# A change to a kernel

A Trainium2 kernel in raw Bass. Each change is traced through the code before it is run; then its result is given, and at the end why.

## The inputs

From the reference program:

~~~python
kernel_name = 'mk_prb_d1_jaxref_r8_723c67'
~~~

The reference program's inputs, by name, type and shape:

~~~text
L0_attn_x: float32 [8, 512, 128]
L0_attn_ln_g: float32 [128]
L0_attn_ln_b: float32 [128]
L0_attn_w_qkv: float32 [128, 384]
L0_attn_b_qkv: float32 [384]
L0_attn_w_rel: float32 [8, 16]
L0_attn_w_out: float32 [128, 128]
L0_attn_b_out: float32 [128]
L0_ffn_W_r: float32 [128, 128]
L0_ffn_W_k: float32 [128, 128]
L0_ffn_W_v: float32 [128, 128]
L0_ffn_mu_r: float32 [128]
L0_ffn_mu_k: float32 [128]
~~~

## The kernel

This version passes the check below.

~~~python
from contextlib import ExitStack
import numpy as np
import concourse.bass as bass
from concourse import mybir
B, T, C, H, HD = 8, 512, 128, 16, 8
P = 128
TB = T // P
G = H // 4
STEPS = G * TB
LEAD = 6
HALF = 64
H2 = H // 2
Q_PARTS = (0, 1, 0)
K_PARTS = (0, 0, 1)
NPROD = len(Q_PARTS)
KREL = NPROD * HD
KMAX = 2 * KREL
KROWS = KMAX + 2
SCORE_HEADS = (0, 2, 1, 3)
MAX_HEADS = (1, 3, 0, 2)
VW = 32
WARM_UP = 10
AV_AFTER = {"first": 2, "middle": 1, "last": 2}
RING = 16
EARLY = 4
EPS = 1e-5
SCALE = HD ** -0.5
W_Q, W_K, W_V, W_R, W_KF, W_VF, W_O = range(7)
C_G, C_B, C_BQ, C_BK, C_MUR, C_MUK = range(6)
PLAN = {
    0: [("xaT", "next"), None, None],
    1: [("q", "next"), None, None],
    2: [("k", "next"), ("m1", "this"), None],
    4: [("xnT", "next"), ("inv", "prev"), None],
    5: [None, ("o0", "end"), None],
    6: [("r", "next"), ("m2", "this"), None],
    8: [("kf", "next"), None, None],
    9: [("v", "next"), ("o1", "end"), None],
    10: [("out", "prev"), ("m3", "this"), None],
    12: [("kv", "next"), None, None],
    13: [("o2", "end"), None, None],
    14: [None, ("m0", "next"), None],
}
def plan(kind, unit, place):
    use = PLAN.get(unit, [None] * 3)[place]
    return None if use is None or use[1] in {"first": ("prev", "end"), "middle": ("end",), "last": ("next",)}[kind] else use
def bank(tile):
    return 1 if tile == 4 * STEPS - 1 else tile % 3
def since_bank(tile):
    back = 1
    while bank((tile - back) % (4 * STEPS)) != bank(tile):
        back += 1
    return back
def rows_of(head, count):
    first = HALF * (head % 2)
    return slice(first, first + count)
def build(nc, x, weights, cols, rows, rel_in, k_rel, ident, out, scratch, rel_scratch, o_scratch, inv_scratch):
    fp32, fp32r, i32 = mybir.dt.float32, mybir.dt.float32r, mybir.dt.int32
    ALU, ACT, AX = mybir.AluOpType, mybir.ActivationFunctionType, mybir.AxisListType
    ctx = ExitStack()
    with ctx:
        def sb(name, shape, dt=fp32):
            return ctx.enter_context(nc.sbuf_tensor(name, shape, dt))
        def sem(name):
            return ctx.enter_context(nc.semaphore(name))
        w_sb = sb("w_sb", [P, 7, C])
        c_sb = sb("c_sb", [P, 6])
        table_in = sb("table_in", [P, 1])
        mu_rest = sb("mu_rest", [P, 2])
        row_sb = sb("row_sb", [P, 2, C])
        idf = sb("idf", [P, P])
        rel_sb = sb("rel_sb", [2 * HD, P + T])
        kr_sb = sb("kr_sb", [KROWS - KREL, T])
        x_all = sb("x_all", [P, B, TB, C])
        stats = sb("stats", [P, B, TB, 6])
        moments = sb("moments", [P, B * TB, 2])
        lnw = sb("lnw", [P, 2, B * TB])
        lny = sb("lny", [P, 2, B * TB])
        lnt = sb("lnt", [P, 2, B * TB])
        x_less_mean = sb("x_less_mean", [P, TB, C])
        xn_tok = sb("xn_tok", [P, TB, C])
        xa_tok = sb("xa_tok", [P, TB, C])
        xnT = sb("xnT", [P, 1 + T])
        xaT = sb("xaT", [P, T])
        rel_full = sb("rel_full", [P, T])
        rel_parts = sb("rel_parts", [P, 2, T], fp32r)
        full = [sb(f"full_{n}", [P, T]) for n in "qk"]
        parts = [sb(f"parts_{n}", [P, 2, T], fp32r) for n in "qk"]
        Q = sb("Q", [P, H2, T], fp32r)
        K = sb("K", [P, H2, T], fp32r)
        negmax = sb("negmax", [P, 2, 16])
        nm_rows = sb("nm_rows", [16, 2, 2, P], fp32r)
        v_stage = sb("v_stage", [P, TB, C])
        V = sb("V", [P, TB, H, VW])
        probs = sb("probs", [P, RING, T])
        o_raw = sb("o_raw", [P, T])
        rsum = sb("rsum", [P, 2, TB, 4])
        sums = sb("sums", [P, T // HD])
        inv = sb("inv", [P, T // HD])
        oC = sb("oC", [P, T])
        invC = sb("invC", [P, T])
        o_n = sb("o_n", [P, TB, C])
        oT = sb("oT", [P, T])
        mix_a = sb("mix_a", [P, T])
        mix_b = sb("mix_b", [P, T])
        xrT = sb("xrT", [P, T])
        xkT = sb("xkT", [P, T])
        th = sb("th", [P, TB, C])
        gate = sb("gate", [P, TB, C])
        relu = sb("relu", [P, T])
        kact = sb("kact", [P, T])
        kv_sb = sb("kv_sb", [P, TB, C])
        ffn = sb("ffn", [P, TB, C])
        xb = sb("xb", [P, TB, C])
        res_next = sb("res_next", [P, TB, C])
        res = sb("res", [P, TB, C])
        y_sb = sb("y_sb", [P, TB, C])
        max_ps = ctx.enter_context(nc.psum_tensor("max_ps", [P, 3, T], fp32))
        sc_ps = ctx.enter_context(nc.psum_tensor("sc_ps", [P, 3, T], fp32))
        av_ps = ctx.enter_context(nc.psum_tensor("av_ps", [P, T], fp32))
        sh_ps = ctx.enter_context(nc.psum_tensor("sh_ps", [P, T], fp32))
        sh_tok = sh_ps[:, :].rearrange("p (j c) -> p j c", j=TB)
        sh_heads = sh_ps[:, :].rearrange("p (j h w) -> p j h w", j=TB, w=VW)
        sh_m = sh_ps[0:16, 0:P]
        def product_of(n, b):
            return sc_ps[:, 0, :] if n == 1 and isinstance(b, int) and b == 0 else sh_ps[:, :]
        x_first_loaded = sem("x_first_loaded")
        x_early_loaded = sem("x_early_loaded")
        x_late_loaded = sem("x_late_loaded")
        cols_loaded = sem("cols_loaded")
        qk_weights_loaded = sem("qk_weights_loaded")
        weights_loaded = sem("weights_loaded")
        rel_loaded = sem("rel_loaded")
        rows_loaded = sem("rows_loaded")
        ident_loaded = sem("ident_loaded")
        kr_loaded = sem("kr_loaded")
        krel_loaded = [sem(f"krel{n}_loaded") for n in range(2)]
        rel_written = sem("rel_written")
        qrel_loaded = [sem(f"qrel{n}_loaded") for n in range(2)]
        scratch_written = [sem(f"scratch_{n}_written") for n in "qk"]
        slab_loaded = [sem(f"slab{g}_loaded") for g in range(G)]
        m_loaded = [sem(f"m{g}_loaded") for g in range(G)]
        y_stored = sem("y_stored")
        max_tile = sem("max_tile")
        score_tile = sem("score_tile")
        av_step = sem("av_step")
        xnT_made = sem("xnT_made")
        xaT_made = sem("xaT_made")
        q_made = sem("q_made")
        k_made = sem("k_made")
        v_made = sem("v_made")
        r_made = sem("r_made")
        kf_made = sem("kf_made")
        kv_made = sem("kv_made")
        m_made = sem("m_made")
        o_made = sem("o_made")
        onT_made = sem("onT_made")
        out_made = sem("out_made")
        rows_maxed = sem("rows_maxed")
        probs_ready = sem("probs_ready")
        small_ready = sem("small_ready")
        zeros_ready = sem("zeros_ready")
        stats_ready = sem("stats_ready")
        ln_chain = sem("ln_chain")
        later_stats = sem("later_stats")
        newton_chain = sem("newton_chain")
        less_mean = sem("less_mean")
        xn_ready = sem("xn_ready")
        xa_ready = sem("xa_ready")
        xnT_ready = sem("xnT_ready")
        xaT_ready = sem("xaT_ready")
        full_ready = [sem(f"full_{n}_ready") for n in "qk"]
        high_ready = [sem(f"high_{n}_ready") for n in "qk"]
        parts_ready = [sem(f"parts_{n}_ready") for n in "qk"]
        rel_made = sem("rel_made")
        rel_full_ready = sem("rel_full_ready")
        rel_high_ready = sem("rel_high_ready")
        rel_parts_ready = sem("rel_parts_ready")
        m_high = sem("m_high")
        m_low = sem("m_low")
        v_staged = sem("v_staged")
        v_ready = sem("v_ready")
        mix_chain = sem("mix_chain")
        xr_ready = sem("xr_ready")
        xk_ready = sem("xk_ready")
        th_ready = sem("th_ready")
        relu_ready = sem("relu_ready")
        gate_ready = sem("gate_ready")
        kact_ready = sem("kact_ready")
        xb_ready = sem("xb_ready")
        kv_read = sem("kv_read")
        ffn_ready = sem("ffn_ready")
        res_next_ready = sem("res_next_ready")
        res_ready = sem("res_ready")
        o_raw_ready = sem("o_raw_ready")
        rsum_ready = sem("rsum_ready")
        o_written = sem("o_written")
        sums_loaded = sem("sums_loaded")
        inv_ready = sem("inv_ready")
        inv_written = sem("inv_written")
        o_loaded = sem("o_loaded")
        o_n_ready = sem("o_n_ready")
        oT_ready = sem("oT_ready")
        y_ready = sem("y_ready")
        waited = sem("waited")
        block = ctx.enter_context(nc.Block())
        def bodies(eng, body):
            body("first", 0)
            with eng.Fori(1, B - 1) as b:
                body("middle", b)
            body("last", B - 1)
        def chain(eng, sem_, base):
            done = [base]
            def link(ins):
                ins.then_inc(sem_, 1)
                done[0] = done[0] + 1
                eng.wait_ge(sem_, done[0])
            return link
        def positive(v):
            return not isinstance(v, int) or v > 0
        def slab_loads(b):
            return 64 * (b + 1)
        def by_head(tensor):
            return tensor.rearrange("(p h r) t -> p r h t", p=2, r=KREL)
        def load_rows(eng, operand, base, tensor, heads, signal):
            for p in range(2):
                first = HALF * p + base
                eng.dma_start(operand[first:first + KREL, heads, :].bitcast(fp32),
                              by_head(tensor)[p, :, heads]).then_inc(signal, 16)
        def write_part(eng, tensor, src, of, part, signal):
            slots = [a for a, which in enumerate(of) if which == part]
            step = slots[1] - slots[0] if len(slots) > 1 else 1
            rows_of_part = tensor.rearrange("(c a) t -> c a t", a=NPROD)[:, slots[0]:slots[-1] + 1:step, :]
            eng.dma_start(rows_of_part, src[:, part:part + 1, :].bitcast(fp32).to_broadcast([P, len(slots), T])).then_inc(signal, 16)
        def settle(eng):
            eng.sem_inc(waited, 1)
        @block.sync
        def _(sp):
            def write_scratch(n):
                for part in range(2):
                    write_part(sp, scratch[n], parts[n], (Q_PARTS, K_PARTS)[n], part, scratch_written[n])
            def load_slab(g):
                for n, operand in enumerate((Q, K)):
                    load_rows(sp, operand, 0, scratch[n], slice(2 * g, 2 * g + 2), slab_loaded[g])
            def load_m(g, b):
                after = (b - 1) * 4 * STEPS + 16 * (g + 1)
                if positive(after):
                    sp.wait_ge(score_tile, after)
                    settle(sp)
                for p, ready in enumerate((m_high, m_low)):
                    sp.wait_ge(ready, 4 * b + g + 1)
                    settle(sp)
                    sp.dma_start(Q[KMAX + p::HALF, 2 * g:2 * g + 2, :].bitcast(fp32),
                                 nm_rows[:, g % 2, p, :].bitcast(fp32)).then_inc(m_loaded[g], 16)
            def slab(g, b):
                after = (b - 1) * 4 * STEPS + 16 * (g + 1)
                if positive(after):
                    sp.wait_ge(score_tile, after)
                    settle(sp)
                load_slab(g)
            raw = o_scratch.rearrange("(h w) t -> h w t", w=VW)
            def write_o(g, b):
                sp.wait_ge(o_raw_ready, 4 * b + g + 1)
                settle(sp)
                if g == 0 and positive(b):
                    sp.wait_ge(o_loaded, 32 * b)
                    settle(sp)
                sp.dma_start(o_scratch[P * g:P * (g + 1)], o_raw[:, :]).then_inc(o_written, 16)
            def load_sums(b):
                sp.wait_ge(o_written, 64 * (b + 1))
                settle(sp)
                if positive(b):
                    sp.wait_ge(inv_ready, b)
                    settle(sp)
                sp.dma_start(sums[:, :], raw[:, HD, :].rearrange("h (e t) -> h e t", e=HD)).then_inc(sums_loaded, 16)
            def write_inv(b):
                sp.wait_ge(inv_ready, b + 1)
                settle(sp)
                if positive(b):
                    sp.wait_ge(o_loaded, 32 * b)
                    settle(sp)
                sp.dma_start(inv_scratch.rearrange("h (e t) -> (h e) t", e=HD), inv[:, :]).then_inc(inv_written, 16)
            def load_o(b):
                sp.wait_ge(inv_written, 16 * (b + 1))
                settle(sp)
                if positive(b):
                    sp.wait_ge(oT_ready, b)
                    settle(sp)
                sp.dma_start(oC[:, :], raw[:, 0:HD, :]).then_inc(o_loaded, 16)
                sp.dma_start(invC[:, :], inv_scratch[:, None, :].to_broadcast([H, HD, T])).then_inc(o_loaded, 16)
            def store(b):
                sp.wait_ge(y_ready, b + 1)
                settle(sp)
                sp.dma_start(out[bass.ds(b, 1)].rearrange("o (j p) c -> p (o j) c", p=P), y_sb[:, :, :]).then_inc(y_stored, 16)
            sp.dma_start(x_all[:, 0], x[0].rearrange("(j p) c -> p j c", p=P)).then_inc(x_first_loaded, 16)
            sp.dma_start(rel_sb[:, :], rel_in).then_inc(rel_loaded, 16)
            sp.dma_start(idf[:, :], ident).then_inc(ident_loaded, 16)
            sp.dma_start(kr_sb[:, :], k_rel).then_inc(kr_loaded, 16)
            sp.dma_start(w_sb[:, 0:W_V, :], weights[:, 0:W_V, :]).then_inc(qk_weights_loaded, 16)
            sp.dma_start(x_all[:, 1:EARLY], x[1:EARLY].rearrange("b (j p) c -> p b j c", p=P)).then_inc(x_early_loaded, 16)
            def load_krel(hs, signal):
                for p in range(2):
                    first = HALF * p + KREL
                    sp.dma_start(K[first:first + KROWS - KREL, hs, :].bitcast(fp32),
                                 kr_sb[:, None, :].to_broadcast([KROWS - KREL, hs.stop - hs.start, T])).then_inc(signal, 16)
            first, others = slice(0, 2), slice(2, H2)
            sp.wait_ge(kr_loaded, 16)
            load_krel(first, krel_loaded[0])
            sp.wait_ge(rel_high_ready, 1)
            write_part(sp, rel_scratch, rel_parts, Q_PARTS, 0, rel_written)
            sp.wait_ge(rel_parts_ready, 1)
            write_part(sp, rel_scratch, rel_parts, Q_PARTS, 1, rel_written)
            sp.wait_ge(high_ready[0], 1)
            write_part(sp, scratch[0], parts[0], Q_PARTS, 0, scratch_written[0])
            sp.wait_ge(parts_ready[0], 1)
            write_part(sp, scratch[0], parts[0], Q_PARTS, 1, scratch_written[0])
            sp.dma_start(w_sb[:, W_V:, :], weights[:, W_V:, :]).then_inc(weights_loaded, 16)
            sp.wait_ge(rel_written, 32)
            load_rows(sp, Q, KREL, rel_scratch, first, qrel_loaded[0])
            sp.wait_ge(scratch_written[0], 32)
            load_rows(sp, Q, 0, scratch[0], first, slab_loaded[0])
            sp.wait_ge(scratch_written[1], 32)
            load_slab(1)
            load_krel(others, krel_loaded[1])
            load_rows(sp, Q, KREL, rel_scratch, others, qrel_loaded[1])
            load_slab(2)
            load_slab(3)
            load_m(0, 0)
            def body(kind, b):
                if kind != "first":
                    write_o(3, b - 1)
                    load_sums(b - 1)
                if kind == "last":
                    load_m(1, b)
                    write_inv(b - 1)
                    load_o(b - 1)
                    load_m(2, b)
                    store(b - 1)
                    load_m(3, b)
                    return
                for g in range(G):
                    sp.wait_ge(slab_loaded[g], slab_loads(b))
                    settle(sp)
                sp.wait_ge(parts_ready[0], b + 2)
                settle(sp)
                write_scratch(0)
                load_m(1, b)
                sp.wait_ge(parts_ready[1], b + 2)
                settle(sp)
                write_scratch(1)
                for n in range(2):
                    sp.wait_ge(scratch_written[n], 32 * (b + 2))
                    settle(sp)
                slab(0, b + 1)
                if kind != "first":
                    write_inv(b - 1)
                    load_o(b - 1)
                write_o(0, b)
                load_m(2, b)
                slab(1, b + 1)
                write_o(1, b)
                if kind != "first":
                    store(b - 1)
                load_m(3, b)
                slab(2, b + 1)
                write_o(2, b)
                load_m(0, b + 1)
                slab(3, b + 1)
            bodies(sp, body)
            store(B - 1)
            sp.wait_ge(y_stored, 16 * B)
        @block.tensor
        def _(pe):
            last_use = []
            def take_bank(name, b):
                if last_use:
                    before, of = last_use
                    count = of + 1
                    if before[0] == "m":
                        done, count = m_low, 4 * of + int(before[1]) + 1
                    elif before[0] == "o" and before[1].isdigit():
                        done, count = o_n_ready, int(before[1]) + 1
                    elif before in ("q", "k"):
                        n = "qk".index(before)
                        done, count = (full_ready[n], of) if positive(of) else (parts_ready[n], 1)
                    else:
                        done = {"xnT": xnT_ready, "xaT": xaT_ready, "v": v_staged, "r": th_ready, "kf": relu_ready,
                                "kv": kv_read, "onT": oT_ready, "out": y_ready}[before]
                    pe.wait_ge(done, count)
                last_use[:] = name, b
            def transposes(src, made, ready=None, base=0):
                for j in range(TB):
                    if ready is not None:
                        pe.wait_ge(ready, base + j + 1)
                    last = nc.tensor.transpose(sh_ps[:, j * P:(j + 1) * P], src[:, j * P:(j + 1) * P], idf[:, :])
                last.then_inc(made, 1)
            def by_token(lhs, w, made):
                for j in range(TB):
                    last = nc.tensor.matmul(sh_ps[:, j * P:(j + 1) * P], lhs[:, j * P:(j + 1) * P],
                                            w_sb[:, w, :], start=True, stop=True)
                last.then_inc(made, 1)
            def by_channel(w, rhs, made):
                nc.tensor.matmul(sh_ps[:, :], w_sb[:, w, :], rhs[:, :], start=True, stop=True).then_inc(made, 1)
            flat = "p j c -> p (j c)"
            def use(name, b):
                if name == "inv":
                    return
                take_bank(name, b)
                if name == "xnT":
                    transposes(xn_tok[:, :, :].rearrange(flat), xnT_made, xn_ready, 4 * b)
                elif name == "xaT":
                    transposes(xa_tok[:, :, :].rearrange(flat), xaT_made, xa_ready, 4 * b)
                elif name == "q":
                    pe.wait_ge(xaT_ready, b + 1)
                    by_channel(W_Q, xaT, q_made)
                elif name == "k":
                    by_channel(W_K, xaT, k_made)
                elif name == "v":
                    by_token(xaT, W_V, v_made)
                elif name == "r":
                    pe.wait_ge(xr_ready, b + 1)
                    by_token(xrT, W_R, r_made)
                elif name == "kf":
                    pe.wait_ge(xk_ready, b + 1)
                    by_channel(W_KF, xkT, kf_made)
                elif name == "kv":
                    pe.wait_ge(kact_ready, b + 1)
                    by_token(kact, W_VF, kv_made)
                elif name[0] == "m":
                    g = int(name[1])
                    pe.wait_ge(rows_maxed, b * 4 * STEPS + 16 * (g + 1))
                    nc.tensor.transpose(sh_m, negmax[:, g % 2, :], idf[:, :]).then_inc(m_made, 1)
                elif name == "onT":
                    pe.wait_ge(o_n_ready, 4)
                    transposes(o_n[:, :, :].rearrange(flat), onT_made)
                elif name == "out":
                    pe.wait_ge(oT_ready, b + 1)
                    by_token(oT, W_O, out_made)
                else:
                    pe.wait_ge(o_raw_ready, 4 * b + int(name[1]) + 1)
                    transposes(o_raw, o_made)
            def max_tile_of(tile, b):
                g, i = tile // 16, tile % 16 // 4
                head = 4 * g + MAX_HEADS[tile % 4]
                n = b * 4 * STEPS + tile
                if tile % 16 == 0:
                    pe.wait_ge(slab_loaded[g], slab_loads(b))
                    if isinstance(b, int) and b == 0 and g < 2:
                        pe.wait_ge(krel_loaded[g], 32)
                        pe.wait_ge(qrel_loaded[g], 32)
                free = n - since_bank(tile) + 1
                if positive(free):
                    pe.wait_ge(rows_maxed, free)
                part = rows_of(head, KMAX)
                nc.tensor.matmul(max_ps[:, bank(tile), :], Q[part, head // 2, i * P:(i + 1) * P], K[part, head // 2, :],
                                 start=True, stop=True).then_inc(max_tile, 1)
            def score_tile_of(s, b, i):
                g, kt = s // 4, s % 4
                n = b * 4 * STEPS + 4 * s + i
                if kt == 0 and i == 0:
                    pe.wait_ge(m_loaded[g], 32 * (b + 1))
                free = n - since_bank(4 * s + i) + 1
                if positive(free):
                    pe.wait_ge(probs_ready, free)
                head = 4 * g + SCORE_HEADS[i]
                part = rows_of(head, KROWS)
                nc.tensor.matmul(sc_ps[:, bank(4 * s + i), :], K[part, head // 2, kt * P:(kt + 1) * P], Q[part, head // 2, :],
                                 start=True, stop=True).then_inc(score_tile, 1)
            def av(s, b):
                g, kt = s // 4, s % 4
                pe.wait_ge(probs_ready, b * 4 * STEPS + 4 * s + 4)
                if kt == 0:
                    pe.wait_ge(v_ready, 4 * b + g + 1)
                    if positive(4 * b + g):
                        pe.wait_ge(o_raw_ready, 4 * b + g)
                for i, hg in enumerate(SCORE_HEADS):
                    last = nc.tensor.matmul(av_ps[VW * hg:VW * (hg + 1), :], V[:, kt, 4 * g + hg, :],
                                            probs[:, (4 * s + i) % RING, :], start=kt == 0, stop=kt == TB - 1)
                last.then_inc(av_step, 1)
            def keep_warm(count):
                for _ in range(count):
                    nc.tensor.transpose(av_ps[:, 0:P], idf[:, :], idf[:, :])
            pe.wait_ge(rel_loaded, 16)
            nc.tensor.matmul(sc_ps[:, 1, :], rel_sb[:, 0:P], rel_sb[:, P:], start=True, stop=True).then_inc(rel_made, 1)
            pe.wait_ge(ident_loaded, 16)
            keep_warm(WARM_UP)
            use("xaT", 0)
            keep_warm(4)
            pe.wait_ge(qk_weights_loaded, 16)
            use("q", 0)
            nc.tensor.matmul(sc_ps[:, 0, :], w_sb[:, W_K, :], xaT[:, :], start=True, stop=True).then_inc(k_made, 1)
            use("xnT", 0)
            keep_warm(52)
            pe.wait_ge(parts_ready[1], 1)
            pe.wait_ge(rel_full_ready, 1)
            pe.wait_ge(weights_loaded, 16)
            between = {2: "v", 6: "r", 10: "kf", 16: "m0", 20: "kv"}
            for t in range(4 * LEAD):
                max_tile_of(t, 0)
                if t in between:
                    use(between[t], 0)
            def body(kind, b):
                of = {"prev": b - 1, "this": b, "next": b + 1, "end": b}
                last_use[:] = ("kv" if kind == "first" else "m0"), b
                for s in range(STEPS):
                    for i in range(4):
                        ahead = 4 * (s + LEAD) + i
                        if ahead < 4 * STEPS:
                            max_tile_of(ahead, b)
                        elif kind != "last":
                            max_tile_of(ahead - 4 * STEPS, b + 1)
                        score_tile_of(s, b, i)
                        if i == AV_AFTER[kind] and s > 0:
                            av(s - 1, b)
                        elif i == AV_AFTER[kind] and kind != "first":
                            av(STEPS - 1, b - 1)
                        if i < 3 and plan(kind, s, i) is not None:
                            name, whose = plan(kind, s, i)
                            use(name, of[whose])
            bodies(pe, body)
            av(STEPS - 1, B - 1)
            for name in ("o3", "onT", "out"):
                use(name, B - 1)
        @block.scalar
        def _(act):
            def exp_tile(s, b, i):
                n = b * 4 * STEPS + 4 * s + i
                if i == 0:
                    before = b * STEPS + s - RING // 4 + 1
                    if positive(before):
                        act.wait_ge(av_step, before)
                act.wait_ge(score_tile, n + 1)
                nc.scalar.activation(probs[:, (4 * s + i) % RING, :], sc_ps[:, bank(4 * s + i), :], ACT.Exp,
                                     scale=SCALE).then_inc(probs_ready, 1)
            def read_av(s, b):
                act.wait_ge(av_step, b * STEPS + s + 1)
                n = 4 * b + s // 4
                if isinstance(b, int) and b == B - 1 and s >= 4:
                    act.wait_ge(o_made, s // 4)
                elif positive(n):
                    act.wait_ge(o_written, 16 * n)
                nc.scalar.copy(o_raw[:, :], av_ps[:, :]).then_inc(o_raw_ready, 1)
            def read_out(name, b):
                if name == "xnT":
                    act.wait_ge(xnT_made, b + 1)
                    if positive(b):
                        act.wait_ge(xk_ready, b)
                    ins, done = nc.scalar.copy(xnT[:, 1:], sh_ps[:, :]), xnT_ready
                elif name == "xaT":
                    act.wait_ge(xaT_made, b + 1)
                    if positive(b):
                        act.wait_ge(v_made, b)
                    ins, done = nc.scalar.activation(xaT[:, :], sh_ps[:, :], ACT.Identity, bias=c_sb[:, C_B:C_B + 1],
                                                     scale=c_sb[:, C_G:C_G + 1]), xaT_ready
                elif name in ("q", "k"):
                    n = "qk".index(name)
                    act.wait_ge((q_made, k_made)[n], b + 1)
                    bias = c_sb[:, (C_BQ, C_BK)[n]:(C_BQ, C_BK)[n] + 1]
                    if positive(b):
                        act.wait_ge(parts_ready[n], b)
                        ins, done = nc.scalar.activation(full[n][:, :], product_of(n, b), ACT.Identity, bias=bias), full_ready[n]
                    else:
                        ins, done = nc.scalar.activation(parts[n][:, 0, :], product_of(n, b), ACT.Identity,
                                                         bias=bias), high_ready[n]
                elif name == "r":
                    act.wait_ge(r_made, b + 1)
                    if positive(b):
                        act.wait_ge(gate_ready, b)
                    ins, done = nc.scalar.activation(th[:, :, :], sh_tok, ACT.Tanh, scale=0.5), th_ready
                elif name == "kf":
                    act.wait_ge(kf_made, b + 1)
                    if positive(b):
                        act.wait_ge(kact_ready, b)
                    ins, done = nc.scalar.activation(relu[:, :], sh_ps[:, :], ACT.Relu), relu_ready
                elif name == "v":
                    act.wait_ge(v_made, b + 1)
                    if positive(4 * b):
                        act.wait_ge(v_ready, 4 * b)
                    ins, done = nc.scalar.copy(v_stage[:, :, :], sh_tok), v_staged
                elif name == "kv":
                    act.wait_ge(kv_made, b + 1)
                    if positive(b):
                        act.wait_ge(ffn_ready, b)
                    ins, done = nc.scalar.copy(kv_sb[:, :, :], sh_tok), kv_read
                elif name == "onT":
                    act.wait_ge(onT_made, 1)
                    act.wait_ge(out_made, b)
                    ins, done = nc.scalar.copy(oT[:, :], sh_ps[:, :]), oT_ready
                elif name[0] == "m":
                    g = int(name[1])
                    act.wait_ge(m_made, 4 * b + g + 1)
                    before = b if g >= 2 else b - 1
                    if positive(before + (g >= 2)):
                        act.wait_ge(m_loaded[(g + 2) % 4], 32 * (before + 1))
                    ins, done = nc.scalar.copy(nm_rows[:, g % 2, 0, :], sh_m), m_high
                else:
                    return
                ins.then_inc(done, 1)
            act.dma_start(c_sb[:, :], cols).then_inc(cols_loaded, 16)
            act.dma_start(x_all[:, EARLY:], x[EARLY:].rearrange("b (j p) c -> p b j c", p=P)).then_inc(x_late_loaded, 16)
            act.dma_start(row_sb[:, :, :], rows.partition_broadcast(P)).then_inc(rows_loaded, 16)
            act.wait_ge(cols_loaded, 16)
            nc.scalar.activation(table_in[:, :], c_sb[:, 0:1], ACT.Exp)
            act.wait_ge(rel_made, 1)
            nc.scalar.activation(rel_full[:, :], sc_ps[:, 1, :], ACT.Identity, scale=1.0 / SCALE).then_inc(rel_full_ready, 1)
            for name in ("xaT", "q", "k"):
                read_out(name, 0)
            for part, done in enumerate((high_ready, parts_ready)):
                act.wait_ge(done[1], 1)
                write_part(act, scratch[1], parts[1], K_PARTS, part, scratch_written[1])
            read_out("xnT", 0)
            act.wait_ge(scratch_written[1], 32)
            load_rows(act, K, 0, scratch[1], slice(0, 2), slab_loaded[0])
            for name in ("v", "r", "kf", "m0", "kv"):
                read_out(name, 0)
            def body(kind, b):
                of = {"prev": b - 1, "this": b, "next": b + 1, "end": b}
                for s in range(STEPS):
                    for i in range(4):
                        exp_tile(s, b, i)
                        if i == AV_AFTER[kind] and s % 4 == 0 and s > 0:
                            read_av(s - 1, b)
                        elif i == AV_AFTER[kind] and s == 0 and kind != "first":
                            read_av(STEPS - 1, b - 1)
                        if i < 3 and plan(kind, s, i) is not None:
                            name, whose = plan(kind, s, i)
                            read_out(name, of[whose])
            bodies(act, body)
            read_av(STEPS - 1, B - 1)
            read_out("onT", B - 1)
        @block.vector
        def _(dve):
            ln = chain(dve, ln_chain, 0)
            def raw_statistics(bs):
                for b in bs:
                    for j in range(TB):
                        nc.vector.bn_stats(stats[:, b, j, :], x_all[:, b, j, :]).then_inc(stats_ready, 1)
            def scales(bs):
                return (a[:, :, bs[0] * TB:(bs[-1] + 1) * TB] for a in (lnw, lny, lnt))
            def statistics(bs):
                n0, n1 = bs[0] * TB, (bs[-1] + 1) * TB
                dve.wait_ge(stats_ready, n1)
                for n in range(n0, n1):
                    last = nc.vector.bn_aggr(moments[:, n, :], stats[:, n // TB, n % TB, :])
                ln(last)
                var = moments[:, n0:n1, 1]
                w, y, _ = scales(bs)
                nc.vector.tensor_scalar(lnw[:, 0, n0:n1], var, EPS, None, ALU.add)
                ln(nc.vector.tensor_scalar(lnw[:, 1, n0:n1], var, 1.0 + EPS, EPS * EPS, ALU.mult, ALU.add))
                ln(nc.vector.tensor_scalar(y.bitcast(i32), w.bitcast(i32), -0.5, float(0x5f3759df), ALU.mult, ALU.add))
            def newton(bs, steps):
                w, y, t = scales(bs)
                for _ in range(steps):
                    ln(nc.vector.scalar_tensor_tensor(t, y, -0.5, y, ALU.mult, ALU.mult))
                    ln(nc.vector.tensor_tensor(t, t, w, ALU.mult))
                    ln(nc.vector.scalar_tensor_tensor(y, t, 1.5, y, ALU.add, ALU.mult))
            def normalise(which):
                for j in range(TB):
                    nc.vector.tensor_scalar((xn_tok, xa_tok)[which][:, j, :], x_all[:, 0, j, :], moments[:, j, 0:1],
                                            lny[:, which, j:j + 1],
                                            ALU.subtract, ALU.mult).then_inc((xn_ready, xa_ready)[which], 1)
            def reduce_tile(tile, b):
                n = b * 4 * STEPS + tile
                pos, i = tile // 4, tile % 4
                g = pos // 4
                if pos % 4 == 0 and i == 0:
                    before = 4 * b + g - 1
                    if positive(before):
                        dve.wait_ge(m_made, before)
                dve.wait_ge(max_tile, n + 1)
                hg = MAX_HEADS[i]
                col = 8 * (hg % 2) + 4 * (hg // 2) + pos % 4
                nc.vector.tensor_reduce(negmax[:, g % 2, col:col + 1], max_ps[:, bank(tile), :], AX.X, ALU.max,
                                        negate=True).then_inc(rows_maxed, 1)
            def read_out(name, b):
                if name == "out":
                    dve.wait_ge(out_made, b + 1)
                    dve.wait_ge(res_ready, b + 1)
                    if positive(b):
                        dve.wait_ge(y_stored, 16 * b)
                    ins = nc.vector.tensor_tensor(y_sb[:, :, :], sh_tok, res[:, :, :], ALU.add)
                    ins.then_inc(y_ready, 1)
                elif name[0] == "m":
                    g = int(name[1])
                    dve.wait_ge(m_high, 4 * b + g + 1)
                    before = b if g >= 2 else b - 1
                    if positive(before + (g >= 2)):
                        dve.wait_ge(m_loaded[(g + 2) % 4], 32 * (before + 1))
                    nc.vector.tensor_tensor(nm_rows[:, g % 2, 1, :], sh_m, nm_rows[:, g % 2, 0, :].bitcast(fp32),
                                            ALU.subtract).then_inc(m_low, 1)
                    return
                elif name == "inv":
                    dve.wait_ge(sums_loaded, 16 * (b + 1))
                    if positive(b):
                        dve.wait_ge(inv_written, 16 * b)
                    nc.vector.reciprocal(inv[:, :], sums[:, :]).then_inc(inv_ready, 1)
                elif name[0] == "o":
                    g = int(name[1])
                    dve.wait_ge(o_made, g + 1)
                    nc.vector.reciprocal(rsum[:, g % 2], sh_heads[:, :, :, HD]).then_inc(rsum_ready, 1)
                    dve.wait_ge(rsum_ready, g + 1)
                    heads = o_n[:, :, :].rearrange("p j (h d) -> p j h d", d=HD)[:, :, 4 * g:4 * g + 4, :]
                    ins = nc.vector.tensor_tensor(heads, sh_heads[:, :, :, 0:HD],
                                                  rsum[:, g % 2][:, :, :, None].to_broadcast([P, TB, 4, HD]), ALU.mult)
                    ins.then_inc(o_n_ready, 1)
            dve.wait_ge(x_first_loaded, 16)
            raw_statistics([0])
            statistics([0])
            newton([0], 3)
            dve.wait_ge(cols_loaded, 16)
            normalise(1)
            normalise(0)
            dve.wait_ge(x_early_loaded, 16)
            raw_statistics(range(1, EARLY))
            for n in range(2):
                dve.wait_ge(high_ready[n], 1)
                bias = (C_BQ, C_BK)[n]
                nc.vector.scalar_tensor_tensor(parts[n][:, 1, :], product_of(n, 0), c_sb[:, bias:bias + 1],
                                               parts[n][:, 0, :].bitcast(fp32), ALU.add, ALU.subtract).then_inc(parts_ready[n], 1)
            dve.wait_ge(x_late_loaded, 16)
            raw_statistics(range(EARLY, B))
            statistics(range(1, B))
            dve.sem_inc(later_stats, 1)
            for t in range(4 * LEAD):
                reduce_tile(t, 0)
                if t == 16:
                    read_out("m0", 0)
            def body(kind, b):
                of = {"prev": b - 1, "this": b, "next": b + 1, "end": b}
                held = None
                for s in range(STEPS):
                    for i in range(4):
                        ahead = 4 * (s + LEAD) + i
                        if ahead < 4 * STEPS:
                            reduce_tile(ahead, b)
                        elif kind != "last":
                            reduce_tile(ahead - 4 * STEPS, b + 1)
                        if held is not None:
                            read_out(*held)
                            held = None
                        if i < 3 and plan(kind, s, i) is not None:
                            name, whose = plan(kind, s, i)
                            if name[0] == "m":
                                held = name, of[whose]
                            else:
                                read_out(name, of[whose])
            bodies(dve, body)
            read_out("o3", B - 1)
            read_out("out", B - 1)
        @block.gpsimd
        def _(pool):
            def cast(dst, src):
                settle(pool)
                return nc.gpsimd.tensor_scalar(dst, src, 1.0, 0.0, ALU.mult, ALU.add)
            def newton_others():
                pool.wait_ge(later_stats, 1)
                settle(pool)
                w, y, t = (a[:, :, TB:] for a in (lnw, lny, lnt))
                link = chain(pool, newton_chain, 0)
                for _ in range(3):
                    link(nc.gpsimd.tensor_tensor(t, y, y, ALU.mult))
                    link(nc.gpsimd.tensor_tensor(t, t, w, ALU.mult))
                    link(nc.gpsimd.tensor_scalar(t, t, -0.5, 1.5, ALU.mult, ALU.add))
                    link(nc.gpsimd.tensor_tensor(y, y, t, ALU.mult))
            def normalise(b):
                def by_token(a):
                    return a[:, :, None].to_broadcast([P, TB, C])
                tokens = bass.ds(b * TB, TB)
                nc.gpsimd.tensor_tensor(x_less_mean[:, :, :], x_all[:, bass.ds(b, 1)].rearrange("p o j c -> p (o j) c"),
                                        by_token(moments[:, tokens, 0]), ALU.subtract).then_inc(less_mean, 1)
                for which, dst, made, ready in ((1, xa_tok, xaT_made, xa_ready), (0, xn_tok, xnT_made, xn_ready)):
                    pool.wait_ge(less_mean, b)
                    pool.wait_ge(made, b)
                    settle(pool)
                    nc.gpsimd.tensor_tensor(dst[:, :, :], x_less_mean[:, :, :], by_token(lny[:, which, tokens]),
                                            ALU.mult).then_inc(ready, 4)
            def split(n, b):
                pool.wait_ge(full_ready[n], b)
                pool.wait_ge(scratch_written[n], 32 * b)
                p = parts[n]
                cast(p[:, 0, :], full[n][:, :]).then_inc(high_ready[n], 1)
                pool.wait_ge(high_ready[n], b + 1)
                nc.gpsimd.tensor_tensor(p[:, 1, :], full[n][:, :], p[:, 0, :].bitcast(fp32), ALU.subtract).then_inc(parts_ready[n], 1)
            def place_v(g, b):
                pool.wait_ge(v_staged, b + 1)
                after = (b - 1) * STEPS + 4 * (g + 1)
                if positive(after):
                    pool.wait_ge(av_step, after)
                cols_of = slice(4 * HD * g, 4 * HD * (g + 1))
                for j in range(TB):
                    last = nc.gpsimd.tensor_tensor(V[:, j, 4 * g:4 * g + 4, 0:HD],
                                                   v_stage[:, j, cols_of].rearrange("p (h d) -> p h d", d=HD),
                                                   row_sb[:, 0, cols_of].rearrange("p (h d) -> p h d", d=HD), ALU.add)
                last.then_inc(v_ready, 1)
            def mix(b):
                pool.wait_ge(xnT_ready, b + 1)
                link = chain(pool, mix_chain, 2 * b)
                for n, (mu, dst, made, ready) in enumerate(((C_MUR, xrT, r_made, xr_ready), (C_MUK, xkT, kf_made, xk_ready))):
                    if n == 1:
                        pool.wait_ge(xr_ready, b + 1)
                    elif positive(b):
                        pool.wait_ge(xk_ready, b)
                    settle(pool)
                    nc.gpsimd.tensor_scalar(mix_a[:, :], xnT[:, 1:], c_sb[:, mu:mu + 1], 0.0, ALU.mult, ALU.add)
                    link(nc.gpsimd.tensor_scalar(mix_b[:, :], xnT[:, 0:T], mu_rest[:, n:n + 1], 0.0, ALU.mult, ALU.add))
                    if positive(b):
                        pool.wait_ge(made, b)
                    nc.gpsimd.tensor_tensor(dst[:, :], mix_a[:, :], mix_b[:, :], ALU.add).then_inc(ready, 1)
            def x_and_bias(b):
                if positive(b):
                    pool.wait_ge(res_next_ready, b)
                    settle(pool)
                nc.gpsimd.tensor_tensor(xb[:, :, :], x_all[:, bass.ds(b, 1)].rearrange("p o j c -> p (o j) c"),
                                        row_sb[:, 1:2, :].to_broadcast([P, TB, C]), ALU.add).then_inc(xb_ready, 1)
            def gate_of(b):
                pool.wait_ge(th_ready, b + 1)
                if positive(b):
                    pool.wait_ge(ffn_ready, b)
                settle(pool)
                nc.gpsimd.tensor_scalar(gate[:, :, :], th[:, :, :], 0.5, 0.5, ALU.mult, ALU.add).then_inc(gate_ready, 1)
            def square(b):
                pool.wait_ge(relu_ready, b + 1)
                if positive(b):
                    pool.wait_ge(kv_made, b)
                nc.gpsimd.tensor_tensor(kact[:, :], relu[:, :], relu[:, :], ALU.mult).then_inc(kact_ready, 1)
            def gated(b):
                pool.wait_ge(kv_read, b + 1)
                pool.wait_ge(gate_ready, b + 1)
                if positive(b):
                    pool.wait_ge(res_next_ready, b)
                nc.gpsimd.tensor_tensor(ffn[:, :, :], kv_sb[:, :, :], gate[:, :, :], ALU.mult).then_inc(ffn_ready, 1)
            def residual(b):
                pool.wait_ge(ffn_ready, b + 1)
                pool.wait_ge(xb_ready, b + 1)
                if positive(b):
                    pool.wait_ge(res_ready, b)
                nc.gpsimd.tensor_tensor(res_next[:, :, :], ffn[:, :, :], xb[:, :, :], ALU.add).then_inc(res_next_ready, 1)
            def normalise_o(b):
                pool.wait_ge(o_loaded, 32 * (b + 1))
                if positive(b):
                    pool.wait_ge(out_made, b)
                nc.gpsimd.tensor_tensor(oT[:, :], oC[:, :], invC[:, :], ALU.mult).then_inc(oT_ready, 1)
            def hand_over(b):
                pool.wait_ge(res_next_ready, b + 1)
                if positive(b):
                    pool.wait_ge(y_ready, b)
                settle(pool)
                cast(res[:, :, :], res_next[:, :, :]).then_inc(res_ready, 1)
            nc.gpsimd.memset(xnT[:, 0:1], 0.0).then_inc(zeros_ready, 1)
            nc.gpsimd.memset(V[:, :, :, HD:VW], 0.0).then_inc(zeros_ready, 1)
            pool.wait_ge(zeros_ready, 2)
            nc.gpsimd.memset(V[:, :, :, HD:HD + 1], 1.0).then_inc(zeros_ready, 1)
            pool.wait_ge(zeros_ready, 3)
            pool.wait_ge(cols_loaded, 16)
            for n, c in enumerate((C_MUR, C_MUK)):
                nc.gpsimd.tensor_scalar(mu_rest[:, n:n + 1], c_sb[:, c:c + 1], -1.0, 1.0, ALU.mult,
                                        ALU.add).then_inc(small_ready, 1)
            pool.wait_ge(small_ready, 2)
            pool.wait_ge(xa_ready, TB)
            pool.wait_ge(rel_full_ready, 1)
            cast(rel_parts[:, 0, :], rel_full[:, :]).then_inc(rel_high_ready, 1)
            pool.wait_ge(rel_high_ready, 1)
            nc.gpsimd.tensor_tensor(rel_parts[:, 1, :], rel_full[:, :], rel_parts[:, 0, :].bitcast(fp32),
                                    ALU.subtract).then_inc(rel_parts_ready, 1)
            mix(0)
            pool.wait_ge(rows_loaded, 16)
            place_v(0, 0)
            gate_of(0)
            square(0)
            for g in range(1, G):
                place_v(g, 0)
            x_and_bias(0)
            newton_others()
            normalise(1)
            gated(0)
            residual(0)
            def body(kind, b):
                if kind == "middle":
                    normalise(b + 1)
                if kind != "first":
                    place_v(3, b)
                if kind != "last":
                    split(0, b + 1)
                    split(1, b + 1)
                    mix(b + 1)
                if kind != "first":
                    normalise_o(b - 1)
                if kind != "last":
                    place_v(0, b + 1)
                    gate_of(b + 1)
                    square(b + 1)
                hand_over(b)
                if kind != "last":
                    x_and_bias(b + 1)
                    gated(b + 1)
                    residual(b + 1)
                    place_v(1, b + 1)
                    place_v(2, b + 1)
            bodies(pool, body)
def kernel(L0_attn_x, L0_attn_ln_g, L0_attn_ln_b, L0_attn_w_qkv, L0_attn_b_qkv, L0_attn_w_rel, L0_attn_w_out,
           L0_attn_b_out, L0_ffn_W_r, L0_ffn_W_k, L0_ffn_W_v, L0_ffn_mu_r, L0_ffn_mu_k):
    import concourse.bacc as bacc
    from concourse.bass_utils import run_bass_kernel_spmd
    a = np.asarray
    w = a(L0_attn_w_qkv).reshape(C, 3, H, HD)
    bias = a(L0_attn_b_qkv).reshape(3, H, HD)
    def by_half(m):
        return np.moveaxis(m.reshape(*m.shape[:-2], H2, 2, HD), -2, -3).reshape(*m.shape[:-2], C)
    weights = np.stack([by_half(w[:, 0]), by_half(w[:, 1]), w[:, 2].reshape(C, C), a(L0_ffn_W_r).T,
                        a(L0_ffn_W_k).T, a(L0_ffn_W_v).T, a(L0_attn_w_out)], axis=1)
    cols = np.stack([a(L0_attn_ln_g), a(L0_attn_ln_b), by_half(bias[0]), by_half(bias[1]), a(L0_ffn_mu_r),
                     a(L0_ffn_mu_k)], axis=1)
    rows = np.stack([bias[2].reshape(C), a(L0_attn_b_out)])
    div = np.exp(np.arange(0, HD, 2, dtype=np.float32) * np.float32(-np.log(10000.0) / HD)).astype(np.float64)
    angle = div[:, None] * np.arange(T)
    sin, cos = np.sin(angle), np.cos(angle)
    rel_in = np.zeros((2, HD, C + T), np.float32)
    rel_in[:, :, C:] = np.stack([np.stack([sin, -cos], 1), np.stack([cos, sin], 1)]).reshape(2, HD, T)
    w_rel = a(L0_attn_w_rel).reshape(HD // 2, 2, H)
    for d in range(HD):
        for which in range(2):
            of_dim = np.zeros((H, HD), np.float32)
            of_dim[:, d] = w_rel[d // 2, which]
            rel_in[which, d, :C] = by_half(of_dim)
    rel_in = rel_in.reshape(2 * HD, C + T)
    key = np.stack([cos, sin], 1).reshape(HD, T).astype(np.float32)
    high = ((key.view(np.uint32) + np.uint32(0x800)) & np.uint32(0xfffff000)).view(np.float32)
    low = key - high
    k_rel = np.concatenate([np.stack([(high, low)[p] for p in K_PARTS], axis=1).reshape(KREL, T), np.ones((2, T), np.float32)])
    ins = {"x": a(L0_attn_x), "weights": weights, "cols": cols, "rows": rows, "rel_in": rel_in, "k_rel": k_rel,
           "ident": np.eye(P, dtype=np.float32)}
    ins = {n: np.ascontiguousarray(v) for n, v in ins.items()}
    nc = bacc.Bacc("TRN2", target_bir_lowering=False, num_devices=1)
    aps = {n: nc.dram_tensor(n, v.shape, mybir.dt.from_np(v.dtype), kind="ExternalInput").ap() for n, v in ins.items()}
    out = nc.dram_tensor("out", (B, T, C), mybir.dt.float32, kind="ExternalOutput").ap()
    scratch = nc.dram_tensor("scratch", (2, NPROD * C, T), mybir.dt.float32, kind="Internal").ap()
    rel_scratch = nc.dram_tensor("rel_scratch", (NPROD * C, T), mybir.dt.float32, kind="Internal").ap()
    o_scratch = nc.dram_tensor("o_scratch", (G * P, T), mybir.dt.float32, kind="Internal").ap()
    inv_scratch = nc.dram_tensor("inv_scratch", (H, T), mybir.dt.float32, kind="Internal").ap()
    build(nc, *(aps[n] for n in ("x", "weights", "cols", "rows", "rel_in", "k_rel", "ident")), out, scratch, rel_scratch, o_scratch,
          inv_scratch)
    return run_bass_kernel_spmd(nc, [ins], core_ids=[0]).results[0]["out"]
~~~

## The check

Each version is built for the chip and then run in the instruction-level simulator with its race detector on. The run must end, and the outputs must be finite and agree with the reference within bounds. A version can fail by a data race, a semaphore race, a deadlock, NaN or inf, wrong values, a read of memory that it has not written, or a refusal by the build. The simulator fills memory that was never written with NaN and refuses most reads of bytes that still belong to an earlier tile.

## Change 1, to the kernel above

~~~diff
--- before.py
+++ after.py
@@ -499,6 +499,11 @@
                 max_tile_of(t, 0)
                 if t in between:
                     use(between[t], 0)
+                else:
+                    for p in (1, 0):
+                        half = rows_of((MAX_HEADS[t % 4] + p) % 2, KMAX)
+                        spare = av_ps[:, :] if half.start == 0 else sc_ps[:, 2, :]
+                        nc.tensor.matmul(spare, Q[half, 0, 0:P], K[half, 0, :], start=True, stop=True)
             def body(kind, b):
                 of = {"prev": b - 1, "this": b, "next": b + 1, "end": b}
                 last_use[:] = ("kv" if kind == "first" else "m0"), b
~~~

### Trace

1. The diff has one hunk, in the PE prologue `for t in range(4 * LEAD)`. For each `t` not in `between`, two matmuls follow `max_tile_of(t, 0)`. They read `Q[half, 0, 0:P]` and `K[half, 0, :]` and write `av_ps` or `sc_ps[:, 2, :]`. They touch no semaphore.

2. Trip count and operands. `t` runs 0..23 and `between` holds 2, 6, 10, 16, 20, so 19 trips add 38 matmuls. At t=0, `MAX_HEADS[0]` is 1: p=1 gives `(1+1)%2 = 0`, rows 0..47, `av_ps`; p=0 gives rows 64..111, `sc_ps` bank 2. At t=3 the head is 2: p=1 gives rows 64..111, bank 2; p=0 gives rows 0..47, `av_ps`. At t=23, `t%4` is 3 and the order is the same. So rows 0..47 always go to `av_ps` and rows 64..111 always to bank 2.

3. Legality. Stationary is 48 x 128 and moving is 48 x 512, both fp32r, starting at partition 0 or 64. The output is 128 x 512 fp32, one 2 KiB bank. These are the shapes of the max matmuls, so operands and bank size fit.

4. Are the Q and K bytes written before t=0's extra read? `max_tile_of(0, 0)` runs first on the queue and waits `slab_loaded[0]` at 64, `krel_loaded[0]` at 32 and `qrel_loaded[0]` at 32. Slab loads fill rows 0..23 and 64..87 of slots 0:2. `load_rows(sp, Q, KREL, rel_scratch, first, ...)` fills Q rows 24..47 and 88..111, and `load_krel(first, ...)` fills K from row 24 and row 88. Slot 0 lies in `slice(0, 2)`. Every byte is present.

5. Does a later DMA overwrite operands still being read? `load_m(0, 0)` can run during these matmuls, but `Q[KMAX + p::HALF, ...]` names partitions 48, 112 and 49, 113, while the new reads stop at 47 and 111. The next slab for slot 0 waits `score_tile` at 16. All new matmuls precede score tile 0 on PE, and the Trainium skill says matmuls start and complete in program order. That wait covers them.

6. Does another engine touch the spare banks? ACT reads `sc_ps[:, 1, :]` for rel and bank 0 for the first k; the vector engine also reads bank 0. Bank 2 has no reader before exp tile 2, which waits `score_tile` at 3. `av_ps` has no reader before `read_av(3, 0)`, which waits `av_step` at 4. No cross-engine overlap appears in either bank.

7. Can two row tiles write one bank together? The skill's PSUM page warns that different row tiles may not write one bank at the same time. During the prologue `av_ps` receives only rows 0..47 and bank 2 only rows 64..111. The max matmul beside them writes `max_ps`, whose reuse waits `rows_maxed`; transposes and projections go to `sh_ps`. The parity test separates the two halves.

8. What of the handover at both ends? Before the loop, `keep_warm(52)` writes `av_ps` with all 128 rows. The next writer there uses rows 0..47, which share row groups with the transposes, so the two are not disjoint concurrent tiles. Max tile 0, with its DMA waits, lies between as well.

9. At the far end, score tile 2 takes `bank(2)` = 2 with no probs wait, since `free` = 2 - 3 + 1 = 0. Its head is `SCORE_HEADS[2]` = 1, rows 64..113: the same row tile as the last bank-2 writes. Score tile 5, head 2 on rows 0..49, waits `probs_ready` at 3. `av(0, 0)` waits `probs_ready` at 4, which follows score tile completions and therefore the extra matmuls.

10. Could leftover data or written-bits leak into results? Score tiles use `start=True, stop=True`. Each `av` group has `start=kt == 0` on its own 32-partition quadrant, which clears that quadrant's bits and overwrites all 512 columns. The spare values vanish.

11. Could a wait now fail? No wait or increment is added, and `take_bank` tracks only `sh_ps`, so `last_use` is unchanged. PE merely does more work before later tiles. No cycle arises.

12. Weighing: no fault found. The riskiest new access is the write of `sc_ps[:, 2, :]` just before score tile 2, which has no semaphore wait on that bank; the line `spare = av_ps[:, :] if half.start == 0 else sc_ps[:, 2, :]` keeps both writers on row tile 64. The forecast is a pass, the remaining doubt being the switch from full-row transposes to half-row matmuls in `av_ps`.

Verdict before the run: it passes the check (chance of passing: 88 in 100).

### Result

The version passed the check. It also gave the right result on a Trainium2 chip.

## Why change 1 passed

A near version failed with a data race:

~~~text
PsumBankConflict: PSUM bank conflict (core 0): PE WRITE(av_ps) and the earlier PE WRITE(av_ps) both use PSUM bank 6, partitions 0-31, and nothing orders them: the earlier instruction is PE instruction #79 and engine PE is only synchronized with PE instructions through #25. PSUM collision: two Tensor Engine matmuls from different row tiles (stationary operands at SBUF partitions 0 and 64, tiling mode 64x128) write the same PSUM bank quadrant (partitions 0-127 and 0-127) without ordering. The PE array runs different row tiles of one tiling mode concurrently; on trn2 this is NRT error 1004 (PSUM_COLLISION) at 4 or more fp32 columns per matmul and silently wrong sums at 1-2 columns.
[cut]
~~~

From that version to this one:

~~~diff
--- before.py
+++ after.py
@@ -503,5 +503,6 @@
                     for p in (1, 0):
                         half = rows_of((MAX_HEADS[t % 4] + p) % 2, KMAX)
-                        nc.tensor.matmul(av_ps[:, :], Q[half, 0, 0:P], K[half, 0, :], start=True, stop=True)
+                        spare = av_ps[:, :] if half.start == 0 else sc_ps[:, 2, :]
+                        nc.tensor.matmul(spare, Q[half, 0, 0:P], K[half, 0, :], start=True, stop=True)
             def body(kind, b):
                 of = {"prev": b - 1, "this": b, "next": b + 1, "end": b}
~~~

The place most likely to break is one PSUM bank shared by matmuls from two row tiles. `rows_of` puts the extra operands at partitions 0..47 or 64..111, and each pair of extra matmuls uses one of each with no wait between them. The Trainium skill's PSUM page says different row tiles cannot access one bank at the same time and that software must order them.

The line `spare = av_ps[:, :] if half.start == 0 else sc_ps[:, 2, :]` gives each row tile its own bank. In the near version both halves went to `av_ps[:, :]`. Its message names two PE writes to `av_ps`, bank 6, from stationary operands at partitions 0 and 64 in mode 64x128, with PE synchronized only through #25.

The later users of both banks hold too. Score tile 2 takes `sc_ps` bank 2 with no wait, but it is head 1, rows 64..113, the same row tile as the spare writes there. Score tile 5, head 2 on rows 0..49, waits `probs_ready` at 3, so tile 2 has been written and read first. `av(0, 0)` waits `probs_ready` at 4, after the spare writes, and its `start=kt == 0` overwrites their values. Neither bank has another reader before then.

The trace in hindsight. The forecast was right, and for the right cause: step 7 decided it by finding that each spare bank receives only one row tile during the prologue. Step 9 has a false count: "`free` = 2 - 3 + 1 = 0". `bank(63)` is 1, so going back from tile 2 the first tile in bank 2 is 62; `since_bank(2)` is 4 and `free` is -1. Neither value is positive, so the tile still has no wait. Step 8 reasoned from shared row groups about the change from full-row transposes to half-row matmuls in `av_ps`, the doubt kept in step 12. The check raised nothing there, and the chip run gave the right result.

To carry over. When adding filler matmuls on half of the PE rows, list for each PSUM bank the start partitions of the stationary operands that write it, up to the next wait that orders them, including the first real matmul that takes the bank over.
